# A change to a kernel

A Trainium2 kernel in raw Bass. Each change is traced through the code before it is run; then its result is given, and at the end why.

## The kernel

This version passes the check below. Parts that the changes do not touch are left out, as marked.

~~~python
from contextlib import ExitStack
import concourse.bass as bass
from concourse import mybir
F32 = mybir.dt.float32
F16 = mybir.dt.float16
BF16 = mybir.dt.bfloat16
U16 = mybir.dt.uint16
U32 = mybir.dt.uint32
ALU = mybir.AluOpType
ACT = mybir.ActivationFunctionType
AX = mybir.AxisListType
P = 128
FP8_MAX = 448.0
FP8_LEAST = 2.0 ** -6
AMAX_LEAST = 1e-12
LN_EPS = 1e-5
KEEP4 = 2.0 ** 20
EXPONENT = 0x7F800000
EXPONENT16 = 0x7F80
HALF16 = 0x0040
WEIGHT_TOP = 2.0 ** 14
WEIGHT_LEAST = 2.0 ** -100
Z_DOWN = 2.0 ** -9
def gated_block(nc, x_in, ctx_in, mask_in, g_xattn, g_ffn, U_in, V_in, W1_in, b1_in, W2_in, b2_in, out):
    B, S, D = x_in.shape
    K, _, R = U_in.shape
    KR = K * R
    T = S // P
    C = D // P
    E = KR // P
    assert T == C == E == 4 and D == KR == 512 and ctx_in.shape[1] == D
    W = T * D
    HW = W // 2
    with ExitStack() as stack:
        def sb(name, shape, dt=F32):
            return stack.enter_context(nc.sbuf_tensor(name, shape, dt))
        def sem(name):
            return stack.enter_context(nc.semaphore(name))
        x = sb("x", [P, B * T, D])
        xn = sb("xn", [P, B, W])
        cx = sb("cx", [P, B, W])
        xq = sb("xq", [P, T, D], F16)
        cq = sb("cq", [P, C, D], F16)
        xqT = sb("xqT", [P, C, S], F16)
        magic = sb("magic", [P, 2, W], BF16)
        shifted = sb("shifted", [P, 2, HW])
# ... lines 47 to 53 left out
        W1_hi, W1_lo = sb("W1_hi", [P, C, D], F16), sb("W1_lo", [P, C, D], F16)
        VT_hi, VT_lo = sb("VT_hi", [P, C, KR], F16), sb("VT_lo", [P, C, KR], F16)
        UT_hi, UT_lo = sb("UT_hi", [P, E, D], F16), sb("UT_lo", [P, E, D], F16)
        W1_raw, V_raw, VT32 = hT[:, :, :], z[:, :, :], z[:, :, :]
        U_raw = zT[:, :, :, :].rearrange("p a e s -> p (a e s)").bitcast(F32).rearrange("p (c q) -> p c q", q=KR)
        U_raw4 = U_raw.rearrange("p c (k r) -> p c k r", r=R)
        UT32 = xn[:, 0, :].rearrange("p (e d) -> p e d", d=D)
        tmask = sb("tmask", [P, B, D])
# ... lines 62 to 65 left out
        tgates = sb("tgates", [P, 2])
        ident = sb("ident", [P, P])
        ident16 = sb("ident16", [P, P], F16)
        ones = sb("ones", [3, P])
# ... lines 70 to 75 left out
        rstd = sb("rstd", [P, B + 1, T])
        nmr = sb("nmr", [P, B + 1, T])
        wsum = sb("wsum", [P, 3])
        wtop = sb("wtop", [3, 1])
        wdiag = sb("wdiag", [3, 3])
        wpow = sb("wpow", [P, 3])
        wup = sb("wup", [P, 3])
        wdown = sb("wdown", [P, 3])
        amax = sb("amax", [P, 2, B])
        amax2 = sb("amax2", [P, 2])
        atop = sb("atop", [2, 1])
        adiag = sb("adiag", [2, 2])
        aall = sb("aall", [P, 2])
        qrec = sb("qrec", [P, 2])
        qscale = sb("qscale", [P, 2])
        qscale20 = sb("qscale20", [P, 2])
# ... lines 92 to 94 left out
        top = sb("top", [P, T])
# ... lines 96 to 100 left out
        prod = [stack.enter_context(nc.psum_tensor(f"prod{t}", [P, 512], F32)) for t in range(4)]
        turn = [stack.enter_context(nc.psum_tensor(f"turn{n}", [P, 512], F32)) for n in range(3)]
        logits = stack.enter_context(nc.psum_tensor("logits", [P, 512], F32))
        top_turned, top_all = logits[:, 0:P], logits[:, P:2 * P]
        def turn_x(t):
            return turn[t % 3][:, :].bitcast(F16)[:, 0:D].rearrange("p (c s) -> p c s", s=P)
        def turn_z(t):
            return turn[(T + t) % 3][:, :].rearrange("p (c s) -> p c s", s=P)
        def turn_y(t):
            return turn[(2 * T + t) % 3][:, :].rearrange("p (c s) -> p c s", s=P)
        x_loaded = [sem(f"x_loaded{b}") for b in range(B)]
        ctx_loaded = [sem(f"ctx_loaded{b}") for b in range(B)]
        w_loaded = [sem(f"w_loaded{n}") for n in range(3)]
        small_loaded = sem("small_loaded")
        mask_loaded = sem("mask_loaded")
        out_stored = sem("out_stored")
        consts_ready = sem("consts_ready")
        ones_laid = sem("ones_laid")
        gates_ready = sem("gates_ready")
        w_summed = sem("w_summed")
        wtop_turned = sem("wtop_turned")
        wdiag_ready = sem("wdiag_ready")
        wall_ready = sem("wall_ready")
        wscale_ready = sem("wscale_ready")
        v_turned = sem("v_turned")
        v_out = sem("v_out")
        u_turned = sem("u_turned")
        u_out = sem("u_out")
        w_hi_ready = sem("w_hi_ready")
        w_lo_ready = sem("w_lo_ready")
        var_ready = sem("var_ready")
        root_ready = sem("root_ready")
        ln_ready = sem("ln_ready")
        xn_ready = sem("xn_ready")
        amax_ready = sem("amax_ready")
        atop_turned = sem("atop_turned")
        adiag_ready = sem("adiag_ready")
        aall_ready = sem("aall_ready")
        mask_added = sem("mask_added")
        tmask_ready = sem("tmask_ready")
        qscale_ready = sem("qscale_ready")
        x_scaled = sem("x_scaled")
        ctx_scaled = sem("ctx_scaled")
        xq_ready = sem("xq_ready")
        cq_ready = sem("cq_ready")
        xq_turned = sem("xq_turned")
        xqT_ready = sem("xqT_ready")
        attn_ready = sem("attn_ready")
        x1_ready = sem("x1_ready")
        y_ready = sem("y_ready")
        y_turned = sem("y_turned")
        y_hi_ready = sem("y_hi_ready")
        y_lo_ready = sem("y_lo_ready")
# ... lines 154 to 168 left out
        def _(sp):
            def load_x(b):
                sp.dma_start(x[:, b * T:(b + 1) * T, :],
                             x_in[b].rearrange("(t p) d -> p t d", p=P)).then_inc(x_loaded[b], 16)
            def load_ctx(b):
                sp.dma_start(cx[:, b, :].rearrange("p (c n) -> p c n", n=D),
                             ctx_in[b].rearrange("(c p) n -> p c n", p=P)).then_inc(ctx_loaded[b], 16)
            for b in range(B):
                load_x(b)
                load_ctx(b)
            sp.dma_start(W1_raw, W1_in.rearrange("(c p) e -> p c e", p=P)).then_inc(w_loaded[0], 16)
            sp.dma_start(V_raw, V_in.rearrange("k r d -> (k r) d").rearrange("(e p) d -> p e d", p=P))\
              .then_inc(w_loaded[1], 16)
            sp.dma_start(tmask[:, :, :].rearrange("p b d -> p (b d)"),
                         mask_in.rearrange("b o d -> o (b d)").to_broadcast([P, B * D])).then_inc(mask_loaded, 16)
            for c in range(C):
                sp.dma_start(U_raw4[:, c], U_in[:, c * P:(c + 1) * P, :].rearrange("k p r -> p k r"))\
                  .then_inc(w_loaded[2], 16)
            for b in range(B):
                for t in range(T):
                    sp.wait_ge(result_ready, T * b + t + 1)
                    sp.dma_start(out[b, t * P:(t + 1) * P, :], x[:, b * T + t, :]).then_inc(out_stored, 16)
            sp.wait_ge(out_stored, 16 * B * T)
        @block.gpsimd
        def _(pool):
            for m in (ident, ident16):
                nc.gpsimd.memset(m[:, :], 0.0).then_inc(ones_laid, 1)
            nc.gpsimd.memset(ones[:, :], 1.0)
            nc.gpsimd.memset(minus_half[:, :], -0.5)
# ... lines 198 to 202 left out
            def inverse_root(n, slot):
                pool.wait_ge(var_ready, n + 1)
                nc.gpsimd.tensor_tensor(root[:, slot, :], ve[:, slot, :], minus_half[:, :], ALU.pow)\
                  .then_inc(root_ready, 1)
            def add_mask(b):
                pool.wait_ge(xn_ready, b + 1)
                for t in range(T):
                    xt = x[:, b * T + t, :]
                    nc.gpsimd.tensor_tensor(xt, xt, tmask[:, b, :], ALU.add).then_inc(mask_added, 1)
            for b in range(B):
                inverse_root(b, b)
            pool.wait_ge(gates_ready, 1)
            pool.wait_ge(mask_loaded, 16)
            nc.gpsimd.tensor_scalar(tmask[:, :, :], tmask[:, :, :], tgates[:, 0:1], 1.0, ALU.mult, ALU.mult)\
              .then_inc(tmask_ready, 1)
            pool.wait_ge(tmask_ready, 1)
            add_mask(0)
            inverse_root(B, B)
            for b in range(1, B):
                add_mask(b)
                inverse_root(B + b, B)
        @block.scalar
        def _(act):
            act.dma_start(gates[:, 0:1], g_xattn.unsqueeze(0).to_broadcast([P, 1])).then_inc(small_loaded, 16)
            act.dma_start(gates[:, 1:2], g_ffn.unsqueeze(0).to_broadcast([P, 1])).then_inc(small_loaded, 16)
            act.dma_start(b2[:, :], b2_in.unsqueeze(0).to_broadcast([P, K])).then_inc(small_loaded, 16)
            act.dma_start(b1[:, :], b1_in.rearrange("(c p) -> p c", p=P),
                          allow_slow_non_contiguous=True).then_inc(small_loaded, 16)
            act.dma_start(W2[:, :, :], W2_in.rearrange("(c p) k -> p c k", p=P)).then_inc(small_loaded, 16)
            def norm_x(b):
                act.wait_ge(ln_ready, b + 1)
                for t in range(T):
                    last = nc.scalar.activation(xn[:, b, t * D:(t + 1) * D], x[:, b * T + t, :], ACT.Identity,
                                                bias=nmr[:, b, t:t + 1], scale=rstd[:, b, t:t + 1])
                last.then_inc(xn_ready, 1)
            def sum_abs(n, raw, junk):
                nc.scalar.activation(junk.bitcast(BF16), raw, ACT.Abs, accum_out=wsum[:, n:n + 1])\
                  .then_inc(w_summed, 1)
            def hi_part(n, hi, raw):
                act.wait_ge(w_summed, n + 1)
                nc.scalar.activation(hi[:, :, :], raw, ACT.Copy, scale=wup[:, n:n + 1]).then_inc(w_hi_ready, 1)
            def scale_half(b, which, h):
                if b:
                    act.wait_ge((xq_ready, cq_ready)[which], 2 * b)
                src = (xn, cx)[which][:, b, h * HW:(h + 1) * HW]
                nc.scalar.activation(magic[:, which, h * HW:(h + 1) * HW], src, ACT.Copy,
                                     scale=qscale20[:, which:which + 1])\
                  .then_inc((x_scaled, ctx_scaled)[which], 1)
                nc.scalar.activation(src, src, ACT.Copy, scale=qscale[:, which:which + 1])\
                  .then_inc((x_scaled, ctx_scaled)[which], 1)
            def turn_out_x(b, tiles=range(T)):
                for t in tiles:
                    act.wait_ge(xq_turned, T * b + t + 1)
                    nc.scalar.activation(xqT[:, :, t * P:(t + 1) * P], turn_x(t), ACT.Copy).then_inc(xqT_ready, 1)
            def norm_x1(b):
                act.wait_ge(ln_ready, B + b + 1)
                for t in range(T + 2):
                    if t < T:
                        nc.scalar.activation(y[:, t, :], x[:, b * T + t, :], ACT.Identity,
                                             bias=nmr[:, B, t:t + 1], scale=rstd[:, B, t:t + 1]).then_inc(y_ready, 1)
                    if t >= 2:
                        act.wait_ge(y_turned, T * b + t - 1)
                        nc.scalar.activation(yT_hi[:, :, (t - 2) * P:(t - 1) * P], turn_y(t - 2), ACT.Copy)\
                          .then_inc(y_hi_ready, 1)
            def relu_h(b, chunks):
                for c in chunks:
                    act.wait_ge(h_ready, C * b + c + 1)
                    nc.scalar.activation(hT[:, c, :], prod[c][:, :], ACT.Relu,
                                         bias=b1[:, c:c + 1], scale=wdown[:, 0:1]).then_inc(relu_ready, 1)
            def exp_low(b):
                act.wait_ge(low_ready, b + 1)
                nc.scalar.activation(ex[:, :, :], low[:, :, :], ACT.Exp).then_inc(ex_ready, 1)
            def hi_z(b):
                for t in range(T):
                    act.wait_ge(z_turned, T * b + t + 1)
                    nc.scalar.activation(zT_hi[:, :, t * P:(t + 1) * P], turn_z(t), ACT.Copy)\
                      .then_inc(z_hi_ready, 1)
            for b in range(B):
                norm_x(b)
            act.wait_ge(small_loaded, 5 * 16)
            nc.scalar.activation(tgates[:, :], gates[:, :], ACT.Tanh).then_inc(gates_ready, 1)
            act.wait_ge(w_loaded[0], 16)
            sum_abs(0, W1_raw, W1_hi[:, :, :])
            act.wait_ge(w_loaded[1], 16)
            sum_abs(1, V_raw, VT_hi[:, :, :])
            act.wait_ge(qscale_ready, 2)
            for which in (1, 0):
                for h in range(2):
                    scale_half(0, which, h)
            act.wait_ge(v_turned, C)
            act.wait_ge(w_summed, 2)
            for c in range(C):
                last = nc.scalar.activation(VT32[:, c, :], prod[c][:, :], ACT.Copy)
            last.then_inc(v_out, 1)
            act.wait_ge(w_loaded[2], 16 * C)
            sum_abs(2, U_raw, UT_hi[:, :, :])
            turn_out_x(0, (0, 1))
            turn_out_x(0, (2, 3))
            act.wait_ge(wscale_ready, 1)
            hi_part(0, W1_hi, W1_raw)
            act.wait_ge(xq_ready, 2)
            for e in range(E):
                act.wait_ge(u_turned, e + 1)
                nc.scalar.activation(UT32[:, e, :], prod[e][:, :], ACT.Copy).then_inc(u_out, 1)
            norm_x1(0)
            act.wait_ge(v_out, 1)
# ... lines 309 to 332 left out
        def _(dve):
            v = nc.vector
            done = [0]
            def link(ins):
                done[0] += 1
                ins.then_inc(dve_done, 1)
            def join(but=0):
                dve.wait_ge(dve_done, done[0] - but)
            def lo_part(n, lo, raw, hi):
                dve.wait_ge(w_hi_ready, n + 1)
                v.scalar_tensor_tensor(lo[:, :, :], raw, wup[:, n:n + 1], hi[:, :, :], ALU.mult, ALU.subtract)\
                 .then_inc(w_lo_ready, 1)
            def over_partitions(n, top, diag, turned, ready):
                dve.wait_ge(turned, 1)
                link(v.tensor_reduce(top[:, :], top_turned[0:n, :], AX.X, ALU.max))
                join()
                v.tensor_scalar(diag[:, :], ident[0:n, 0:n], top[:, :], None, ALU.mult).then_inc(ready, 1)
            def moments(b, slot):
                for t in range(T):
                    link(v.bn_stats(bn[:, t, :], x[:, b * T + t, :]))
                moments_end(slot)
            def moments_end(slot):
                for t in range(T):
                    join(T - 1)
                    link(v.bn_aggr(mv[:, slot, t, :], bn[:, t, :]))
                join()
                v.tensor_scalar(ve[:, slot, :], mv[:, slot, :, 1], LN_EPS, None, ALU.add).then_inc(var_ready, 1)
            def norms(n, slot):
                dve.wait_ge(root_ready, n + 1)
                dve.wait_ge(var_ready, n + 1)
                link(v.tensor_tensor(newt[:, :], root[:, slot, :], root[:, slot, :], ALU.mult))
                join()
                link(v.tensor_tensor(newt[:, :], newt[:, :], ve[:, slot, :], ALU.mult))
                join()
                link(v.tensor_scalar(newt[:, :], newt[:, :], -0.5, 1.5, ALU.mult, ALU.add))
                join()
                link(v.tensor_tensor(rstd[:, slot, :], root[:, slot, :], newt[:, :], ALU.mult))
                join()
                v.scalar_tensor_tensor(nmr[:, slot, :], mv[:, slot, :, 0], -1.0, rstd[:, slot, :],
                                       ALU.mult, ALU.mult).then_inc(ln_ready, 1)
            def x_max(b):
                dve.wait_ge(xn_ready, b + 1)
                link(v.tensor_reduce(amax[:, 0, b:b + 1], xn[:, b, :], AX.X, ALU.max, apply_absolute_value=True))
            def ctx_max(b):
                dve.wait_ge(ctx_loaded[b], 16)
                link(v.tensor_reduce(amax[:, 1, b:b + 1], cx[:, b, :], AX.X, ALU.max, apply_absolute_value=True))
            def quantise(dst, src, which, halves, scaled, count, ready):
                k = len(halves)
                part = [slice(h * HW, (h + 1) * HW) for h in halves]
                m = [magic[:, which, p] for p in part]
                for i in range(k):
                    dve.wait_ge(scaled, count + 2 * halves[i] + 1)
                    link(v.tensor_scalar(m[i].bitcast(U16), m[i].bitcast(U16), EXPONENT16, HALF16,
                                         ALU.bitwise_and, ALU.bitwise_or))
                least = 1.5 * FP8_LEAST * KEEP4
                for i in range(k):
                    join(k - 1)
                    dve.wait_ge(scaled, count + 2 * halves[i] + 2)
                    link(v.scalar_tensor_tensor(shifted[:, halves[i], :], m[i], least, src[:, part[i]],
                                                ALU.max, ALU.add))
                for i in range(k):
                    join(k - 1)
                    link(v.scalar_tensor_tensor(dst[:, part[i]], m[i], least, shifted[:, halves[i], :],
                                                ALU.max, ALU.subtract))
                for i in range(k):
                    join(k - 1 - i)
                    v.tensor_scalar(dst[:, part[i]], dst[:, part[i]], FP8_MAX, -FP8_MAX, ALU.min, ALU.max)\
                     .then_inc(ready, 1)
            xq2 = xq[:, :, :].rearrange("p t d -> p (t d)")
            cq2 = cq[:, :, :].rearrange("p c n -> p (c n)")
            def quantise_x(b, halves=(0, 1)):
                dve.wait_ge(xq_turned, T * b)
                quantise(xq2, xn[:, b, :], 0, halves, x_scaled, 4 * b, xq_ready)
            def quantise_ctx(b, halves=(0, 1)):
                dve.wait_ge(attn_ready, T * b)
                quantise(cq2, cx[:, b, :], 1, halves, ctx_scaled, 4 * b, cq_ready)
            def add_attn(b, t):
                dve.wait_ge(attn_ready, T * b + t + 1)
                dve.wait_ge(mask_added, T * b + t + 1)
                xt = x[:, b * T + t, :]
                v.scalar_tensor_tensor(xt, prod[t][:, :], undo_a[:, :], xt, ALU.mult, ALU.add)\
                 .then_inc(x1_ready, 1)
                dve.wait_ge(x1_ready, T * b + t + 1)
                link(v.bn_stats(bn[:, t, :], xt))
            def lo_y(b, t):
                dve.wait_ge(y_hi_ready, T * b + t + 1)
                here = slice(t * P, (t + 1) * P)
                v.tensor_tensor(yT_lo[:, :, here], turn_y(t), yT_hi[:, :, here], ALU.subtract)\
                 .then_inc(y_lo_ready, 1)
            def softmax_down(b):
                dve.wait_ge(logits_ready, b + 1)
                lg = logits[:, 0:T * K].rearrange("p (t k) -> p t k", k=K)
                link(v.tensor_tensor(logit[:, :, :], lg, b2[:, :].unsqueeze(1).to_broadcast([P, T, K]), ALU.add))
                join()
                link(v.tensor_reduce(top[:, :], logit[:, :, :], AX.X, ALU.max))
                join()
                v.tensor_tensor(low[:, :, :], logit[:, :, :], top[:, :].unsqueeze(2).to_broadcast([P, T, K]),
                                ALU.subtract).then_inc(low_ready, 1)
            def softmax_up(b):
                dve.wait_ge(ex_ready, b + 1)
                link(v.tensor_reduce(tot[:, :], ex[:, :, :], AX.X, ALU.add))
                join()
                link(v.reciprocal(rtot[:, :], tot[:, :]))
                join()
                link(v.tensor_tensor(alpha[:, :, :], ex[:, :, :], rtot[:, :].unsqueeze(2).to_broadcast([P, T, K]),
                                     ALU.mult))
                join()
            def weigh(b, t):
                dve.wait_ge(vy_ready, T * b + t + 1)
                if t == 0:
                    dve.wait_ge(z_turned, T * b)
                v.scalar_tensor_tensor(z[:, t, :].rearrange("p (k r) -> p k r", r=R),
                                       prod[t][:, :].rearrange("p (k r) -> p k r", r=R), Z_DOWN,
                                       alpha[:, t, :].unsqueeze(2).to_broadcast([P, K, R]),
                                       ALU.mult, ALU.mult).then_inc(z_ready, 1)
            def lo_z(b, t):
                dve.wait_ge(z_hi_ready, T * b + t + 1)
                here = slice(t * P, (t + 1) * P)
                v.tensor_tensor(zT_lo[:, :, here], turn_z(t), zT_hi[:, :, here], ALU.subtract)\
                 .then_inc(z_lo_ready, 1)
            def add_ffn(b, t):
                dve.wait_ge(o_ready, T * b + t + 1)
                xt = x[:, b * T + t, :]
                v.scalar_tensor_tensor(xt, prod[t][:, :], undo_o[:, :], xt, ALU.mult, ALU.add)\
                 .then_inc(result_ready, 1)
            for b in range(B):
                dve.wait_ge(x_loaded[b], 16)
                moments(b, b)
                if b:
                    x_max(b - 1)
                ctx_max(b)
                norms(b, b)
            x_max(B - 1)
            join()
            v.tensor_reduce(amax2[:, :], amax[:, :, :], AX.X, ALU.max).then_inc(amax_ready, 1)
            dve.wait_ge(consts_ready, 2)
            over_partitions(2, atop, adiag, atop_turned, adiag_ready)
            dve.wait_ge(aall_ready, 1)
            link(v.tensor_scalar(aall[:, :], top_all[:, 0:2], AMAX_LEAST, None, ALU.max))
            join()
            link(v.reciprocal(qrec[:, :], aall[:, :]))
            join()
            v.tensor_scalar(qscale20[:, :], qrec[:, :], -FP8_MAX, KEEP4, ALU.mult, ALU.mult).then_inc(qscale_ready, 1)
            v.tensor_scalar(qscale[:, :], qrec[:, :], -FP8_MAX, None, ALU.mult).then_inc(qscale_ready, 1)
            link(v.tensor_scalar(aall[:, :], aall[:, :], 1.0 / FP8_MAX, None, ALU.mult))
            dve.wait_ge(gates_ready, 1)
            join()
            link(v.tensor_tensor(undo_a[:, :], aall[:, 0:1], aall[:, 1:2], ALU.mult))
            join()
            link(v.tensor_tensor(undo_a[:, :], undo_a[:, :], tgates[:, 0:1], ALU.mult))
            quantise_ctx(0, (0,))
            quantise_ctx(0, (1,))
            quantise_x(0, (0,))
            over_partitions(3, wtop, wdiag, wtop_turned, wdiag_ready)
            quantise_x(0, (1,))
            dve.wait_ge(wall_ready, 1)
            link(v.tensor_scalar(wpow[:, :], top_all[:, 0:3], WEIGHT_LEAST, None, ALU.max))
            join()
            link(v.tensor_scalar(wpow[:, :].bitcast(U32), wpow[:, :].bitcast(U32), EXPONENT, None, ALU.bitwise_and))
            join()
            link(v.reciprocal(wup[:, :], wpow[:, :]))
            link(v.tensor_scalar(wdown[:, :], wpow[:, :], 1.0 / WEIGHT_TOP, None, ALU.mult))
            join()
            v.tensor_scalar(wup[:, :], wup[:, :], WEIGHT_TOP, None, ALU.mult).then_inc(wscale_ready, 1)
            add_attn(0, 0)
            add_attn(0, 1)
# ... lines 499 to 503 left out
            link(v.tensor_tensor(undo_o[:, :], undo_o[:, :], tgates[:, 1:2], ALU.mult))
            dve.wait_ge(wscale_ready, 1)
            norms(B, B)
            lo_part(0, W1_lo, W1_raw, W1_hi)
            for t in range(T):
                lo_y(0, t)
            lo_part(1, VT_lo, VT32, VT_hi)
            lo_part(2, UT_lo, UT32, UT_hi)
            for b in range(B):
                ahead = b + 1 < B
                if ahead:
# ... lines 515 to 534 left out
                    add_attn(b + 1, 3)
                    moments_end(B)
                    norms(B + b + 1, B)
                add_ffn(b, 0)
                add_ffn(b, 1)
                add_ffn(b, 2)
                if ahead:
# ... lines 542 to 545 left out
        def _(pe):
            mm, transpose = nc.tensor.matmul, nc.tensor.transpose
            def turn_tile(dst, src, eye):
                for c in range(4):
                    last = transpose(dst[:, c, :], src[:, c * P:(c + 1) * P], eye)
                return last
# ... lines 552 to 559 left out
                    last = mm(dst, a_lo(c), m_hi(c), start=False, stop=(c == 3))
                    next(between, None)
                return last
            def spread(src, n, top, diag, turned, wanted, ready, meanwhile=None):
                transpose(top_turned[0:n, :], src, ident[:, :]).then_inc(turned, 1)
                if meanwhile:
                    meanwhile()
                pe.wait_ge(wanted, 1)
                mm(top_all[:, 0:n], ones[0:n, :], diag[:, :], start=True, stop=True).then_inc(ready, 1)
            pe.wait_ge(consts_ready, 2)
            pe.wait_ge(w_loaded[1], 16)
            for c in range(C):
                for e in range(E):
                    last = transpose(prod[c][:, e * P:(e + 1) * P], V_raw[:, e, c * P:(c + 1) * P], ident[:, :])
                last.then_inc(v_turned, 1)
            pe.wait_ge(amax_ready, 1)
            spread(amax2[:, :], 2, atop, adiag, atop_turned, adiag_ready, aall_ready)
            def turn_xq(b, tiles=range(T)):
                for t in tiles:
                    pe.wait_ge(xq_ready, 2 * b + t // 2 + 1)
                    if t == 3:
                        pe.wait_ge(xqT_ready, T * b + 1)
                    elif b:
                        pe.wait_ge(y_lo_ready, T * (b - 1) + t + 2)
                    turn_tile(turn_x(t), xq[:, t, :], ident16[:, :]).then_inc(xq_turned, 1)
            def attend(b, t):
                if t == 0:
                    pe.wait_ge(cq_ready, 2 * b + 2)
                if b:
                    pe.wait_ge(z_ready, T * (b - 1) + t + 1)
                pe.wait_ge(xqT_ready, T * b + t + 1)
                for c in range(C):
                    last = mm(prod[t][:, :], xqT[:, c, t * P:(t + 1) * P], cq[:, c, :],
                              start=(c == 0), stop=(c == C - 1))
                last.then_inc(attn_ready, 1)
            def turn_y1(b, t):
                pe.wait_ge(y_ready, T * b + t + 1)
                if t == 3:
                    pe.wait_ge(y_lo_ready, T * b + 1)
                elif b:
                    pe.wait_ge(z_lo_ready, T * (b - 1) + t + 2)
                turn_tile(turn_y(t), y[:, t, :], ident[:, :]).then_inc(y_turned, 1)
            def hidden(b):
                pe.wait_ge(y_lo_ready, T * b + T)
                for e in range(C):
                    if b:
                        pe.wait_ge(result_ready, T * (b - 1) + e + 1)
                    cols = slice(e * P, (e + 1) * P)
                    three_pass(prod[e][:, :], lambda c: W1_hi[:, c, cols], lambda c: W1_lo[:, c, cols],
                               lambda c: yT_hi[:, c, :], lambda c: yT_lo[:, c, :]).then_inc(h_ready, 1)
            def v_products(b, t, between=()):
                rows = slice(t * P, (t + 1) * P)
                three_pass(prod[t][:, :], lambda c: yT_hi[:, c, rows], lambda c: yT_lo[:, c, rows],
                           lambda c: VT_hi[:, c, :], lambda c: VT_lo[:, c, :], between).then_inc(vy_ready, 1)
            def logit_products(b):
                for t in range(T):
                    for c in range(C):
                        last = mm(logits[:, t * K:(t + 1) * K], hT[:, c, t * P:(t + 1) * P], W2[:, c, :],
                                  start=(c == 0), stop=(c == C - 1))
                        if (t, c) == (T - 1, C - 1):
                            last.then_inc(logits_ready, 1)
                        if c % 2:
                            yield
            def turn_z1(b, t, ahead):
                pe.wait_ge(z_ready, T * b + t + 1)
                if t == 3:
                    pe.wait_ge(z_lo_ready, T * b + 1)
                elif ahead:
                    pe.wait_ge(xqT_ready, T * (b + 1) + t + 2)
                turn_tile(turn_z(t), z[:, t, :], ident[:, :]).then_inc(z_turned, 1)
            def o_products(b, t, ahead):
                pe.wait_ge(z_lo_ready, T * b + t + 1)
                if ahead:
                    pe.wait_ge(x1_ready, T * (b + 1) + t + 1)
                rows = slice(t * P, (t + 1) * P)
                three_pass(prod[t][:, :], lambda c: zT_hi[:, c, rows], lambda c: zT_lo[:, c, rows],
                           lambda c: UT_hi[:, c, :], lambda c: UT_lo[:, c, :]).then_inc(o_ready, 1)
            pe.wait_ge(v_out, 1)
            pe.wait_ge(w_summed, 3)
            pe.wait_ge(qscale_ready, 1)
            spread(wsum[:, :], 3, wtop, wdiag, wtop_turned, wdiag_ready, wall_ready, lambda: turn_xq(0, (0, 1)))
            attend(0, 0)
            attend(0, 1)
            turn_xq(0, (2, 3))
# ... lines 644 to 689 left out
_INS = ["x", "ctx_2048", "mask_Bx1xS2_ff0", "g_xattn", "g_ffn", "L0_ffn_U", "L0_ffn_V", "L0_ffn_W1", "L0_ffn_b1",
        "L0_ffn_W2", "L0_ffn_b2"]
def kernel(**inputs):
# ... lines 693 to 697 left out
    for name in _INS:
        a = np.ascontiguousarray(inputs[name])
        arrays[f"in_{name}"] = a
        args.append(nc.dram_tensor(f"in_{name}", a.shape, mybir.dt.from_np(a.dtype), kind="ExternalInput").ap())
    out = nc.dram_tensor("out", arrays["in_x"].shape, F32, kind="ExternalOutput").ap()
# ... lines 703 to 706 left out
~~~

## The check

Each version is built for the chip and then run in the instruction-level simulator with its race detector on. The run must end, and the outputs must be finite and agree with the reference within bounds. A version can fail by a data race, a semaphore race, a deadlock, NaN or inf, wrong values, a read of memory that it has not written, or a refusal by the build. The simulator fills memory that was never written with NaN and refuses most reads of bytes that still belong to an earlier tile.

## Change 1, to the kernel above

~~~diff
--- before.py
+++ after.py
@@ -17,6 +17,7 @@
 KEEP4 = 2.0 ** 20
 EXPONENT = 0x7F800000
 EXPONENT16 = 0x7F80
+LEAST16 = 1.5 * FP8_LEAST * KEEP4
 HALF16 = 0x0040
 WEIGHT_TOP = 2.0 ** 14
 WEIGHT_LEAST = 2.0 ** -100
@@ -54,6 +55,8 @@
         W1_hi, W1_lo = sb("W1_hi", [P, C, D], F16), sb("W1_lo", [P, C, D], F16)
         VT_hi, VT_lo = sb("VT_hi", [P, C, KR], F16), sb("VT_lo", [P, C, KR], F16)
         UT_hi, UT_lo = sb("UT_hi", [P, E, D], F16), sb("UT_lo", [P, E, D], F16)
+        xq2 = xq[:, :, :].rearrange("p t d -> p (t d)")
+        cq2 = cq[:, :, :].rearrange("p c n -> p (c n)")
         W1_raw, V_raw, VT32 = hT[:, :, :], z[:, :, :], z[:, :, :]
         U_raw = zT[:, :, :, :].rearrange("p a e s -> p (a e s)").bitcast(F32).rearrange("p (c q) -> p c q", q=KR)
         U_raw4 = U_raw.rearrange("p c (k r) -> p c k r", r=R)
@@ -83,8 +86,7 @@
         wdown = sb("wdown", [P, 3])
         amax = sb("amax", [P, 2, B])
         amax2 = sb("amax2", [P, 2])
-        atop = sb("atop", [2, 1])
-        adiag = sb("adiag", [2, 2])
+        atop = [sb("atop_x", [1, 1]), sb("atop_ctx", [1, 1])]
         aall = sb("aall", [P, 2])
         qrec = sb("qrec", [P, 2])
         qscale = sb("qscale", [P, 2])
@@ -101,17 +103,20 @@
         prod = [stack.enter_context(nc.psum_tensor(f"prod{t}", [P, 512], F32)) for t in range(4)]
         turn = [stack.enter_context(nc.psum_tensor(f"turn{n}", [P, 512], F32)) for n in range(3)]
         logits = stack.enter_context(nc.psum_tensor("logits", [P, 512], F32))
-        top_turned, top_all = logits[:, 0:P], logits[:, P:2 * P]
+        top_bank = [turn[0], turn[1], logits]
+        turned_at, all_at = slice(0, P), slice(P, P + 1)
         def turn_x(t):
             return turn[t % 3][:, :].bitcast(F16)[:, 0:D].rearrange("p (c s) -> p c s", s=P)
         def turn_z(t):
             return turn[(T + t) % 3][:, :].rearrange("p (c s) -> p c s", s=P)
         def turn_y(t):
             return turn[(2 * T + t) % 3][:, :].rearrange("p (c s) -> p c s", s=P)
+        x_begun = sem("x_begun")
         x_loaded = [sem(f"x_loaded{b}") for b in range(B)]
         ctx_loaded = [sem(f"ctx_loaded{b}") for b in range(B)]
         w_loaded = [sem(f"w_loaded{n}") for n in range(3)]
         small_loaded = sem("small_loaded")
+        mask_begun = sem("mask_begun")
         mask_loaded = sem("mask_loaded")
         out_stored = sem("out_stored")
         consts_ready = sem("consts_ready")
@@ -126,28 +131,32 @@
         v_out = sem("v_out")
         u_turned = sem("u_turned")
         u_out = sem("u_out")
+        w_scaled = sem("w_scaled")
         w_hi_ready = sem("w_hi_ready")
         w_lo_ready = sem("w_lo_ready")
         var_ready = sem("var_ready")
         root_ready = sem("root_ready")
         ln_ready = sem("ln_ready")
         xn_ready = sem("xn_ready")
-        amax_ready = sem("amax_ready")
-        atop_turned = sem("atop_turned")
-        adiag_ready = sem("adiag_ready")
-        aall_ready = sem("aall_ready")
+        amax_ready = [sem("amax_x_ready"), sem("amax_ctx_ready")]
+        atop_turned = [sem("atop_x_turned"), sem("atop_ctx_turned")]
+        atop_ready = [sem("atop_x_ready"), sem("atop_ctx_ready")]
+        aall_ready = [sem("aall_x_ready"), sem("aall_ctx_ready")]
         mask_added = sem("mask_added")
         tmask_ready = sem("tmask_ready")
-        qscale_ready = sem("qscale_ready")
+        qscale_ready = [sem("qscale_x_ready"), sem("qscale_ctx_ready")]
         x_scaled = sem("x_scaled")
         ctx_scaled = sem("ctx_scaled")
+        shifted_ready = sem("shifted_ready")
+        grid_ready = sem("grid_ready")
         xq_ready = sem("xq_ready")
         cq_ready = sem("cq_ready")
         xq_turned = sem("xq_turned")
         xqT_ready = sem("xqT_ready")
         attn_ready = sem("attn_ready")
         x1_ready = sem("x1_ready")
-        y_ready = sem("y_ready")
+        y_even_ready = sem("y_even_ready")
+        y_odd_ready = sem("y_odd_ready")
         y_turned = sem("y_turned")
         y_hi_ready = sem("y_hi_ready")
         y_lo_ready = sem("y_lo_ready")
@@ -173,17 +182,23 @@
             def load_ctx(b):
                 sp.dma_start(cx[:, b, :].rearrange("p (c n) -> p c n", n=D),
                              ctx_in[b].rearrange("(c p) n -> p c n", p=P)).then_inc(ctx_loaded[b], 16)
-            for b in range(B):
+            for t in range(0, T, 2):
+                sp.dma_start(x[:, t:t + 2, :], x_in[0, t * P:(t + 2) * P, :].rearrange("(t p) d -> p t d", p=P))\
+                  .then_inc(x_loaded[0] if t else x_begun, 16)
+            for b in range(1, B):
                 load_x(b)
-                load_ctx(b)
+                load_ctx(b - 1)
+            load_ctx(B - 1)
+            sp.dma_start(tmask[:, 0, :], mask_in[0].to_broadcast([P, D])).then_inc(mask_begun, 16)
             sp.dma_start(W1_raw, W1_in.rearrange("(c p) e -> p c e", p=P)).then_inc(w_loaded[0], 16)
             sp.dma_start(V_raw, V_in.rearrange("k r d -> (k r) d").rearrange("(e p) d -> p e d", p=P))\
               .then_inc(w_loaded[1], 16)
-            sp.dma_start(tmask[:, :, :].rearrange("p b d -> p (b d)"),
-                         mask_in.rearrange("b o d -> o (b d)").to_broadcast([P, B * D])).then_inc(mask_loaded, 16)
             for c in range(C):
                 sp.dma_start(U_raw4[:, c], U_in[:, c * P:(c + 1) * P, :].rearrange("k p r -> p k r"))\
                   .then_inc(w_loaded[2], 16)
+            sp.dma_start(tmask[:, 1:, :].rearrange("p b d -> p (b d)"),
+                         mask_in[1:].rearrange("b o d -> o (b d)").to_broadcast([P, (B - 1) * D]))\
+              .then_inc(mask_loaded, 16)
             for b in range(B):
                 for t in range(T):
                     sp.wait_ge(result_ready, T * b + t + 1)
@@ -209,15 +224,37 @@
                 for t in range(T):
                     xt = x[:, b * T + t, :]
                     nc.gpsimd.tensor_tensor(xt, xt, tmask[:, b, :], ALU.add).then_inc(mask_added, 1)
+            def grid(n, part, which, dst):
+                pool.wait_ge(shifted_ready, n + 1)
+                nc.gpsimd.tensor_tensor(dst[:, part], magic[:, which, part], shifted[:, n % 2, :], ALU.subtract)\
+                  .then_inc(grid_ready, 1)
+            def lo_part(n, lo, raw, hi):
+                pool.wait_ge(w_hi_ready, n + 1)
+                nc.gpsimd.tensor_scalar(raw, raw, wup[:, n:n + 1], 1.0, ALU.mult, ALU.mult).then_inc(w_scaled, 1)
+                pool.wait_ge(w_scaled, n + 1)
+                nc.gpsimd.tensor_tensor(lo[:, :, :], raw, hi[:, :, :], ALU.subtract).then_inc(w_lo_ready, 1)
+            def scale_mask(b):
+                nc.gpsimd.tensor_scalar(tmask[:, b, :], tmask[:, b, :], tgates[:, 0:1], 1.0, ALU.mult, ALU.mult)\
+                  .then_inc(tmask_ready, 1)
             for b in range(B):
                 inverse_root(b, b)
             pool.wait_ge(gates_ready, 1)
-            pool.wait_ge(mask_loaded, 16)
-            nc.gpsimd.tensor_scalar(tmask[:, :, :], tmask[:, :, :], tgates[:, 0:1], 1.0, ALU.mult, ALU.mult)\
-              .then_inc(tmask_ready, 1)
+            pool.wait_ge(mask_begun, 16)
+            scale_mask(0)
             pool.wait_ge(tmask_ready, 1)
             add_mask(0)
+            halves = [slice(0, HW), slice(HW, W)]
+            grid(0, halves[0], 1, cq2)
+            grid(1, halves[1], 1, cq2)
+            grid(2, halves[1], 0, xq2)
+            lo_part(0, W1_lo, W1_raw, W1_hi)
             inverse_root(B, B)
+            lo_part(1, VT_lo, VT32, VT_hi)
+            lo_part(2, UT_lo, UT32, UT_hi)
+            pool.wait_ge(mask_loaded, 16)
+            for b in range(1, B):
+                scale_mask(b)
+            pool.wait_ge(tmask_ready, B)
             for b in range(1, B):
                 add_mask(b)
                 inverse_root(B + b, B)
@@ -257,9 +294,9 @@
             def norm_x1(b):
                 act.wait_ge(ln_ready, B + b + 1)
                 for t in range(T + 2):
-                    if t < T:
+                    if t < T and t % 2 == 0:
                         nc.scalar.activation(y[:, t, :], x[:, b * T + t, :], ACT.Identity,
-                                             bias=nmr[:, B, t:t + 1], scale=rstd[:, B, t:t + 1]).then_inc(y_ready, 1)
+                                             bias=nmr[:, B, t:t + 1], scale=rstd[:, B, t:t + 1]).then_inc(y_even_ready, 1)
                     if t >= 2:
                         act.wait_ge(y_turned, T * b + t - 1)
                         nc.scalar.activation(yT_hi[:, :, (t - 2) * P:(t - 1) * P], turn_y(t - 2), ACT.Copy)\
@@ -277,25 +314,29 @@
                     act.wait_ge(z_turned, T * b + t + 1)
                     nc.scalar.activation(zT_hi[:, :, t * P:(t + 1) * P], turn_z(t), ACT.Copy)\
                       .then_inc(z_hi_ready, 1)
-            for b in range(B):
-                norm_x(b)
+            norm_x(0)
+            norm_x(1)
             act.wait_ge(small_loaded, 5 * 16)
             nc.scalar.activation(tgates[:, :], gates[:, :], ACT.Tanh).then_inc(gates_ready, 1)
+            norm_x(2)
+            norm_x(3)
             act.wait_ge(w_loaded[0], 16)
             sum_abs(0, W1_raw, W1_hi[:, :, :])
             act.wait_ge(w_loaded[1], 16)
             sum_abs(1, V_raw, VT_hi[:, :, :])
-            act.wait_ge(qscale_ready, 2)
-            for which in (1, 0):
-                for h in range(2):
-                    scale_half(0, which, h)
+            act.wait_ge(qscale_ready[1], 2)
+            scale_half(0, 1, 0)
+            scale_half(0, 1, 1)
+            act.wait_ge(qscale_ready[0], 2)
+            scale_half(0, 0, 1)
+            scale_half(0, 0, 0)
+            act.wait_ge(w_loaded[2], 16 * C)
+            sum_abs(2, U_raw, UT_hi[:, :, :])
             act.wait_ge(v_turned, C)
             act.wait_ge(w_summed, 2)
             for c in range(C):
                 last = nc.scalar.activation(VT32[:, c, :], prod[c][:, :], ACT.Copy)
             last.then_inc(v_out, 1)
-            act.wait_ge(w_loaded[2], 16 * C)
-            sum_abs(2, U_raw, UT_hi[:, :, :])
             turn_out_x(0, (0, 1))
             turn_out_x(0, (2, 3))
             act.wait_ge(wscale_ready, 1)
@@ -338,17 +379,25 @@
                 ins.then_inc(dve_done, 1)
             def join(but=0):
                 dve.wait_ge(dve_done, done[0] - but)
-            def lo_part(n, lo, raw, hi):
-                dve.wait_ge(w_hi_ready, n + 1)
-                v.scalar_tensor_tensor(lo[:, :, :], raw, wup[:, n:n + 1], hi[:, :, :], ALU.mult, ALU.subtract)\
-                 .then_inc(w_lo_ready, 1)
-            def over_partitions(n, top, diag, turned, ready):
-                dve.wait_ge(turned, 1)
-                link(v.tensor_reduce(top[:, :], top_turned[0:n, :], AX.X, ALU.max))
-                join()
-                v.tensor_scalar(diag[:, :], ident[0:n, 0:n], top[:, :], None, ALU.mult).then_inc(ready, 1)
+            def top_x_or_ctx(which):
+                dve.wait_ge(atop_turned[which], 1)
+                v.tensor_reduce(atop[which][:, :], top_bank[which][0:1, turned_at], AX.X, ALU.max)\
+                 .then_inc(atop_ready[which], 1)
+            def scales(which):
+                here = slice(which, which + 1)
+                dve.wait_ge(aall_ready[which], 1)
+                link(v.tensor_scalar(aall[:, here], top_bank[which][:, all_at], AMAX_LEAST, None, ALU.max))
+                join()
+                link(v.reciprocal(qrec[:, here], aall[:, here]))
+                join()
+                v.tensor_scalar(qscale20[:, here], qrec[:, here], -FP8_MAX, KEEP4, ALU.mult, ALU.mult)\
+                 .then_inc(qscale_ready[which], 1)
+                v.tensor_scalar(qscale[:, here], qrec[:, here], -FP8_MAX, None, ALU.mult)\
+                 .then_inc(qscale_ready[which], 1)
             def moments(b, slot):
                 for t in range(T):
+                    if (b, t) == (0, 2):
+                        dve.wait_ge(x_loaded[0], 16)
                     link(v.bn_stats(bn[:, t, :], x[:, b * T + t, :]))
                 moments_end(slot)
             def moments_end(slot):
@@ -376,7 +425,11 @@
             def ctx_max(b):
                 dve.wait_ge(ctx_loaded[b], 16)
                 link(v.tensor_reduce(amax[:, 1, b:b + 1], cx[:, b, :], AX.X, ALU.max, apply_absolute_value=True))
-            def quantise(dst, src, which, halves, scaled, count, ready):
+            def all_max(which):
+                join()
+                v.tensor_reduce(amax2[:, which:which + 1], amax[:, which, :], AX.X, ALU.max)\
+                 .then_inc(amax_ready[which], 1)
+            def quantise(dst, src, which, halves, scaled, count, ready, slot=0):
                 k = len(halves)
                 part = [slice(h * HW, (h + 1) * HW) for h in halves]
                 m = [magic[:, which, p] for p in part]
@@ -384,28 +437,43 @@
                     dve.wait_ge(scaled, count + 2 * halves[i] + 1)
                     link(v.tensor_scalar(m[i].bitcast(U16), m[i].bitcast(U16), EXPONENT16, HALF16,
                                          ALU.bitwise_and, ALU.bitwise_or))
-                least = 1.5 * FP8_LEAST * KEEP4
                 for i in range(k):
                     join(k - 1)
                     dve.wait_ge(scaled, count + 2 * halves[i] + 2)
-                    link(v.scalar_tensor_tensor(shifted[:, halves[i], :], m[i], least, src[:, part[i]],
+                    link(v.scalar_tensor_tensor(shifted[:, slot + i, :], m[i], LEAST16, src[:, part[i]],
                                                 ALU.max, ALU.add))
                 for i in range(k):
                     join(k - 1)
-                    link(v.scalar_tensor_tensor(dst[:, part[i]], m[i], least, shifted[:, halves[i], :],
+                    link(v.scalar_tensor_tensor(dst[:, part[i]], m[i], LEAST16, shifted[:, slot + i, :],
                                                 ALU.max, ALU.subtract))
                 for i in range(k):
                     join(k - 1 - i)
                     v.tensor_scalar(dst[:, part[i]], dst[:, part[i]], FP8_MAX, -FP8_MAX, ALU.min, ALU.max)\
                      .then_inc(ready, 1)
-            xq2 = xq[:, :, :].rearrange("p t d -> p (t d)")
-            cq2 = cq[:, :, :].rearrange("p c n -> p (c n)")
+            def begin_grid(n, part, which):
+                scaled = (x_scaled, ctx_scaled)[which]
+                m = magic[:, which, part]
+                at = (0, 2, 0)[n]
+                dve.wait_ge(scaled, at + 1)
+                link(v.tensor_scalar(m.bitcast(U16), m.bitcast(U16), EXPONENT16, HALF16,
+                                     ALU.bitwise_and, ALU.bitwise_or))
+                join()
+                link(v.tensor_scalar(m, m, LEAST16, None, ALU.max))
+                join()
+                dve.wait_ge(scaled, at + 2)
+                if n >= 2:
+                    dve.wait_ge(grid_ready, n - 1)
+                v.tensor_tensor(shifted[:, n % 2, :], m, (xn, cx)[which][:, 0, part], ALU.add)\
+                 .then_inc(shifted_ready, 1)
+            def end_grid(n, part, dst, ready):
+                dve.wait_ge(grid_ready, n + 1)
+                v.tensor_scalar(dst[:, part], dst[:, part], FP8_MAX, -FP8_MAX, ALU.min, ALU.max).then_inc(ready, 1)
             def quantise_x(b, halves=(0, 1)):
                 dve.wait_ge(xq_turned, T * b)
                 quantise(xq2, xn[:, b, :], 0, halves, x_scaled, 4 * b, xq_ready)
             def quantise_ctx(b, halves=(0, 1)):
                 dve.wait_ge(attn_ready, T * b)
-                quantise(cq2, cx[:, b, :], 1, halves, ctx_scaled, 4 * b, cq_ready)
+                quantise(cq2, cx[:, b, :], 1, halves, ctx_scaled, 4 * b, cq_ready, halves[0])
             def add_attn(b, t):
                 dve.wait_ge(attn_ready, T * b + t + 1)
                 dve.wait_ge(mask_added, T * b + t + 1)
@@ -414,6 +482,11 @@
                  .then_inc(x1_ready, 1)
                 dve.wait_ge(x1_ready, T * b + t + 1)
                 link(v.bn_stats(bn[:, t, :], xt))
+            def odd_y(b):
+                dve.wait_ge(ln_ready, B + b + 1)
+                for t in range(1, T, 2):
+                    v.tensor_scalar(y[:, t, :], x[:, b * T + t, :], rstd[:, B, t:t + 1], nmr[:, B, t:t + 1],
+                                    ALU.mult, ALU.add).then_inc(y_odd_ready, 1)
             def lo_y(b, t):
                 dve.wait_ge(y_hi_ready, T * b + t + 1)
                 here = slice(t * P, (t + 1) * P)
@@ -456,37 +529,44 @@
                 v.scalar_tensor_tensor(xt, prod[t][:, :], undo_o[:, :], xt, ALU.mult, ALU.add)\
                  .then_inc(result_ready, 1)
             for b in range(B):
-                dve.wait_ge(x_loaded[b], 16)
+                dve.wait_ge(x_loaded[b] if b else x_begun, 16)
                 moments(b, b)
                 if b:
                     x_max(b - 1)
-                ctx_max(b)
                 norms(b, b)
+                if b:
+                    ctx_max(b - 1)
+            ctx_max(B - 1)
+            all_max(1)
             x_max(B - 1)
-            join()
-            v.tensor_reduce(amax2[:, :], amax[:, :, :], AX.X, ALU.max).then_inc(amax_ready, 1)
-            dve.wait_ge(consts_ready, 2)
-            over_partitions(2, atop, adiag, atop_turned, adiag_ready)
-            dve.wait_ge(aall_ready, 1)
-            link(v.tensor_scalar(aall[:, :], top_all[:, 0:2], AMAX_LEAST, None, ALU.max))
-            join()
-            link(v.reciprocal(qrec[:, :], aall[:, :]))
-            join()
-            v.tensor_scalar(qscale20[:, :], qrec[:, :], -FP8_MAX, KEEP4, ALU.mult, ALU.mult).then_inc(qscale_ready, 1)
-            v.tensor_scalar(qscale[:, :], qrec[:, :], -FP8_MAX, None, ALU.mult).then_inc(qscale_ready, 1)
+            all_max(0)
+            top_x_or_ctx(1)
+            top_x_or_ctx(0)
+            scales(1)
+            scales(0)
+            dve.wait_ge(qscale_ready[0], 2)
             link(v.tensor_scalar(aall[:, :], aall[:, :], 1.0 / FP8_MAX, None, ALU.mult))
             dve.wait_ge(gates_ready, 1)
             join()
             link(v.tensor_tensor(undo_a[:, :], aall[:, 0:1], aall[:, 1:2], ALU.mult))
             join()
             link(v.tensor_tensor(undo_a[:, :], undo_a[:, :], tgates[:, 0:1], ALU.mult))
-            quantise_ctx(0, (0,))
-            quantise_ctx(0, (1,))
-            quantise_x(0, (0,))
-            over_partitions(3, wtop, wdiag, wtop_turned, wdiag_ready)
-            quantise_x(0, (1,))
+            halves = [slice(0, HW), slice(HW, W)]
+            begin_grid(0, halves[0], 1)
+            begin_grid(1, halves[1], 1)
+            end_grid(0, halves[0], cq2, cq_ready)
+            begin_grid(2, halves[1], 0)
+            end_grid(1, halves[1], cq2, cq_ready)
+            dve.wait_ge(grid_ready, 2)
+            quantise(xq2, xn[:, 0, :], 0, (0,), x_scaled, 2, xq_ready, slot=1)
+            dve.wait_ge(wtop_turned, 1)
+            link(v.tensor_reduce(wtop[:, :], top_bank[2][0:3, turned_at], AX.X, ALU.max))
+            dve.wait_ge(consts_ready, 2)
+            join()
+            v.tensor_scalar(wdiag[:, :], ident[0:3, 0:3], wtop[:, :], None, ALU.mult).then_inc(wdiag_ready, 1)
+            end_grid(2, halves[1], xq2, xq_ready)
             dve.wait_ge(wall_ready, 1)
-            link(v.tensor_scalar(wpow[:, :], top_all[:, 0:3], WEIGHT_LEAST, None, ALU.max))
+            link(v.tensor_scalar(wpow[:, :], top_bank[2][:, P:P + 3], WEIGHT_LEAST, None, ALU.max))
             join()
             link(v.tensor_scalar(wpow[:, :].bitcast(U32), wpow[:, :].bitcast(U32), EXPONENT, None, ALU.bitwise_and))
             join()
@@ -504,11 +584,9 @@
             link(v.tensor_tensor(undo_o[:, :], undo_o[:, :], tgates[:, 1:2], ALU.mult))
             dve.wait_ge(wscale_ready, 1)
             norms(B, B)
-            lo_part(0, W1_lo, W1_raw, W1_hi)
+            odd_y(0)
             for t in range(T):
                 lo_y(0, t)
-            lo_part(1, VT_lo, VT32, VT_hi)
-            lo_part(2, UT_lo, UT32, UT_hi)
             for b in range(B):
                 ahead = b + 1 < B
                 if ahead:
@@ -535,6 +613,7 @@
                     add_attn(b + 1, 3)
                     moments_end(B)
                     norms(B + b + 1, B)
+                    odd_y(b + 1)
                 add_ffn(b, 0)
                 add_ffn(b, 1)
                 add_ffn(b, 2)
@@ -560,20 +639,24 @@
                     last = mm(dst, a_lo(c), m_hi(c), start=False, stop=(c == 3))
                     next(between, None)
                 return last
-            def spread(src, n, top, diag, turned, wanted, ready, meanwhile=None):
-                transpose(top_turned[0:n, :], src, ident[:, :]).then_inc(turned, 1)
-                if meanwhile:
-                    meanwhile()
-                pe.wait_ge(wanted, 1)
-                mm(top_all[:, 0:n], ones[0:n, :], diag[:, :], start=True, stop=True).then_inc(ready, 1)
+            def spread_max(which):
+                pe.wait_ge(amax_ready[which], 1)
+                transpose(top_bank[which][0:1, turned_at], amax2[:, which:which + 1], ident[:, :])\
+                    .then_inc(atop_turned[which], 1)
+            def spread_max_end(which):
+                pe.wait_ge(atop_ready[which], 1)
+                mm(top_bank[which][:, all_at], ones[0:1, :], atop[which][:, :], start=True, stop=True)\
+                    .then_inc(aall_ready[which], 1)
             pe.wait_ge(consts_ready, 2)
             pe.wait_ge(w_loaded[1], 16)
             for c in range(C):
                 for e in range(E):
                     last = transpose(prod[c][:, e * P:(e + 1) * P], V_raw[:, e, c * P:(c + 1) * P], ident[:, :])
                 last.then_inc(v_turned, 1)
-            pe.wait_ge(amax_ready, 1)
-            spread(amax2[:, :], 2, atop, adiag, atop_turned, adiag_ready, aall_ready)
+            spread_max(1)
+            spread_max(0)
+            spread_max_end(1)
+            spread_max_end(0)
             def turn_xq(b, tiles=range(T)):
                 for t in tiles:
                     pe.wait_ge(xq_ready, 2 * b + t // 2 + 1)
@@ -593,7 +676,7 @@
                               start=(c == 0), stop=(c == C - 1))
                 last.then_inc(attn_ready, 1)
             def turn_y1(b, t):
-                pe.wait_ge(y_ready, T * b + t + 1)
+                pe.wait_ge((y_even_ready, y_odd_ready)[t % 2], T // 2 * b + t // 2 + 1)
                 if t == 3:
                     pe.wait_ge(y_lo_ready, T * b + 1)
                 elif b:
@@ -636,8 +719,10 @@
                            lambda c: UT_hi[:, c, :], lambda c: UT_lo[:, c, :]).then_inc(o_ready, 1)
             pe.wait_ge(v_out, 1)
             pe.wait_ge(w_summed, 3)
-            pe.wait_ge(qscale_ready, 1)
-            spread(wsum[:, :], 3, wtop, wdiag, wtop_turned, wdiag_ready, wall_ready, lambda: turn_xq(0, (0, 1)))
+            transpose(top_bank[2][0:3, turned_at], wsum[:, :], ident[:, :]).then_inc(wtop_turned, 1)
+            turn_xq(0, (0, 1))
+            pe.wait_ge(wdiag_ready, 1)
+            mm(top_bank[2][:, P:P + 3], ones[:, :], wdiag[:, :], start=True, stop=True).then_inc(wall_ready, 1)
             attend(0, 0)
             attend(0, 1)
             turn_xq(0, (2, 3))
~~~

### Trace

1. Hunks, in order.
- `LEAST16` becomes a module constant; `xq2`, `cq2` move to the outer scope; `atop` becomes two [1,1] tiles and `adiag` goes.
- `top_bank = [turn[0], turn[1], logits]` replaces the slices of `logits`.
- New semaphores: `x_begun`, `mask_begun`, `w_scaled`, `shifted_ready`, `grid_ready`, `atop_ready`; the amax, atop, aall and qscale ones come in pairs, `y_ready` splits in even and odd.
- SP: x[0] in two DMAs, ctx loads one batch later, mask in two DMAs.
- Pool: `grid` 0 to 2, three `lo_part`, `scale_mask` per batch.
- ACT: even y tiles only; `norm_x(2)`, `norm_x(3)` after Tanh; scale waits split, x half 1 before half 0; `sum_abs(2)` earlier.
- DVE: separate ctx and x maxima and scales, `begin_grid`/`end_grid`, `slot`, `odd_y`; `lo_part` goes.
- PE: `spread_max` pairs, inline weight spread, `turn_y1` waits on two semaphores, wait on `qscale_ready` removed.

2. Loads. For t=0, `x_begun` covers x tiles 0,1; for t=2, `x_loaded[0]` covers 2,3. `moments(0,0)` waits `x_begun` first, then `x_loaded[0]` at `(b, t) == (0, 2)`. ACT and Pool reach x[0] through `ln_ready` and `xn_ready`, after all four `bn_stats`. The sequence x1, ctx0, x2, ctx1, x3, ctx2, ctx3 signals one semaphore per transfer. Each semaphore gets one DMA, so no early sum of two transfers can satisfy a wait.

3. Mask. `tmask[:, 0, :]` is guarded by `mask_begun`, `tmask[:, 1:, :]` by `mask_loaded`; the bytes are disjoint. `tmask_ready` reaches 1 before `add_mask(0)` and B before `add_mask(1)`. `norm_x(2)` and `norm_x(3)` imply B=4; the x shape is not printed, but "r4" and the code do not contradict it. `add_mask(b)` still waits `xn_ready` b+1.

4. Could the first DVE loop deadlock? b=1: `x_max(0)` needs `xn_ready` 1, from `norm_x(0)` after `norms(0,0)`. b=3: `x_max(2)` needs `xn_ready` 3, from `norm_x(2)` after Tanh, which waits only for small DMAs. Pool serves the inverse roots right after its constants, before the gates, mask and `grid` work. Closed by `ln_ready` 3 arriving in trip b=2.

5. Maxima. `all_max(1)` joins the ctx reductions; `all_max(0)` joins x. They write columns 1 and 0 of `amax2`; PE may read column 1 while column 0 is written, disjoint bytes. Transposes put [1,128] into `turn[1]`, then `turn[0]`.

6. Can DVE and PE meet in one bank? PE writes `turn[1][:, P:P+1]` after `atop_ready[1]`, hence after the reduce read `turn[1]`. The DVE reduce at that time is on `turn[0]`. The matmul into `turn[0]` waits `atop_ready[0]`; `scales(1)` then reads `turn[1]`. Banks differ each time, as the Trainium skill (PSUM page) demands. The matmul's K is 1, `ones[0:1,:]` times `atop` [1,1], filling all 128 partitions of one column. `consts_ready` 2 precedes it on PE.

7. The removed `pe.wait_ge(qscale_ready, 1)`: who keeps `turn_xq(0,0)` off `turn[0]` while `scales(0)` reads it? `turn_xq` waits `xq_ready` 1, whose DVE chain starts from ACT scaling after `qscale_ready[0]` 2. Tile 1 into `turn[1]` is covered likewise. The `wsum` transpose now goes to an untouched `logits` bank, so it needs no such wait. The matmul to columns 128..130 waits `wdiag_ready`, after the reduce.

8. `aall`: `scales` links and joins write and reciprocal per column; `qscale20` and `qscale` read `qrec` only. The in-place multiply of both columns follows those joins.

9. ACT scaling counts. ctx: half 0 gives 1,2; half 1 gives 3,4; `at=(0,2,0)` gives waits 1,2 for n=0 and 3,4 for n=1. x: half 1 first gives 1,2, matching n=2; half 0 gives 3,4, and `quantise(..., (0,), x_scaled, 2, ...)` waits 3,4. Correct pairing. Later batches start at 4b as before.

10. `shifted` slots. n=0 slot 0, n=1 slot 1, n=2 slot 0 after `grid_ready` 1. `quantise` uses slot 1 after `grid_ready` 2, so `grid(1)` has read it. `grid(2)` reads slot 0 until `grid_ready` 3, which `end_grid(2)` waits for before any later quantise. With `quantise_x(b,(1,))` slot 0 would be reused, but `join(0)` precedes the write.

11. Values. `magic` after masking is 1.5·2^e, positive; LEAST16 = 1.5·2^14 is exact in BF16, so the in-place `max` loses nothing. Shifted = m + (−x); Pool computes m − shifted, the sign of the former expression. The subtraction lands in FP16 and `end_grid` clamps it. Joins separate the mask, max and add.

12. `xq_ready`: half 0 increments first, half 1 second; tiles 0,1 need 1, tiles 2,3 need 2. That agrees. `UT32` overwrites `xn[:,0]` after `xq_ready` 2, later than both reads of xn. `cq_ready` 1 and 2 come from `end_grid(0)` and `end_grid(1)`, after the Pool reads of magic.

13. Pool `lo_part`: it overwrites raw. Does anybody still read it? n=0: `hi_part` is done at `w_hi_ready` 1. n=1, 2: raw is `VT32` in z and `UT32` in xn, with the ACT writer before its `w_hi_ready`. `wup` is a power of two, so the scaled raw is exact; `w_scaled` separates write from read. `wup` itself reaches Pool through `wscale_ready` and ACT.

14. Consumers of lo: `y_lo_ready` from DVE no longer implies `W1_lo`. Visible `hidden` waits `y_lo_ready` and, for b > 0, `result_ready`; any wait on `w_lo_ready` must lie in omitted lines, such as PE lines 644 to 689. `w_lo_ready` has no printed waiter, so one presumably exists there; the content is not guessed. It also decides ordering of hT and z reuse. This stays the open risk.

15. Pool queue order. `lo_part(0)` waits `w_hi_ready` 1, from `hi_part(0)` after `wscale_ready`, which needs `end_grid(2)`, already served. Then `inverse_root(B,B)` frees `norms(B,B)`. Formerly DVE waited for `w_hi_ready` 3 before any `add_attn(1, ·)`, so that count does not depend on masks 1 to 3. No cycle appears.

16. `sum_abs(2)` ahead of the VT32 copies: U's DMAs need nothing from ACT; `w_summed` only grows on one engine, and `w_summed` 2 still covers the V sum. PE's wait for 3 is met sooner.

17. y tiles. `turn_y1` waits even 1, odd 1, even 2, odd 2 (+2b), in order. `odd_y(0)` stands before `lo_y(0,·)`, so tile 1 is available before ACT needs `y_turned` 2. For b+1, may DVE overwrite y[:,1] early? `lo_y(b,3)` waited `y_hi_ready`, which follows `y_turned` 4b+4. `odd_y` waits `ln_ready`, and its two pointer scalars are both FP32. `add_ffn` later overwrites x only after `o_ready`, downstream of y_odd.

18. Removed waits: `consts_ready` on DVE now stands before `wdiag`, the first use of ident. Pool operands are all SBUF and start at partition 0; mixed BF16/FP32 inputs on Pool are new, and the Trainium skill does not say they are barred.

19. Weighing: no printed line yields a fault. The riskiest new access is DVE's overwrite of slots 0 and 1 of `shifted` while Pool reads; `grid_ready, n - 1` and `grid_ready, 2` close it. The unprinted `w_lo_ready` waits leave some doubt. The forecast is a pass.

Verdict before the run: it passes the check (chance of passing: 79 in 100).

### Result

The version passed the check.

## Why change 1 passed

A near version failed with a data race:

~~~text
PsumBankConflict: PSUM bank conflict (core 0): PE WRITE(logits) and the earlier DVE READ(logits) both use PSUM bank 7, partitions 0-31, and nothing orders them: the earlier instruction is DVE instruction #67 and engine PE is only synchronized with DVE instructions through #66.
Prior Instruction I-562 : DVE TensorReduce wait:S[atop_ctx_turned]>=1 out=[dt.float32@atop_ctx_set:[[1, 1], [1, 1]]] in=[dt.float32@logits_set+128:[[512, 1], [1, 128]]] op=AluOpType.max axis=AxisListType.X  update:S[atop_ctx_ready]++1
[cut]
~~~

From that version to this one (the hunks that bear on the fault; 3 others are left out):

~~~diff
--- before.py
+++ after.py
@@ -104,6 +104,6 @@
         turn = [stack.enter_context(nc.psum_tensor(f"turn{n}", [P, 512], F32)) for n in range(3)]
         logits = stack.enter_context(nc.psum_tensor("logits", [P, 512], F32))
-        turned_at, all_at = [slice(n * P, (n + 1) * P) for n in range(3)], [slice(384, 385), slice(385, 386),
-                                                                            slice(386, 389)]
+        top_bank = [turn[0], turn[1], logits]
+        turned_at, all_at = slice(0, P), slice(P, P + 1)
         def turn_x(t):
             return turn[t % 3][:, :].bitcast(F16)[:, 0:D].rearrange("p (c s) -> p c s", s=P)
@@ -382,10 +382,10 @@
             def top_x_or_ctx(which):
                 dve.wait_ge(atop_turned[which], 1)
-                v.tensor_reduce(atop[which][:, :], logits[0:1, turned_at[which]], AX.X, ALU.max)\
+                v.tensor_reduce(atop[which][:, :], top_bank[which][0:1, turned_at], AX.X, ALU.max)\
                  .then_inc(atop_ready[which], 1)
             def scales(which):
                 here = slice(which, which + 1)
                 dve.wait_ge(aall_ready[which], 1)
-                link(v.tensor_scalar(aall[:, here], logits[:, all_at[which]], AMAX_LEAST, None, ALU.max))
+                link(v.tensor_scalar(aall[:, here], top_bank[which][:, all_at], AMAX_LEAST, None, ALU.max))
                 join()
                 link(v.reciprocal(qrec[:, here], aall[:, here]))
@@ -642,9 +642,9 @@
             def spread_max(which):
                 pe.wait_ge(amax_ready[which], 1)
-                transpose(logits[0:1, turned_at[which]], amax2[:, which:which + 1], ident[:, :])\
+                transpose(top_bank[which][0:1, turned_at], amax2[:, which:which + 1], ident[:, :])\
                     .then_inc(atop_turned[which], 1)
             def spread_max_end(which):
                 pe.wait_ge(atop_ready[which], 1)
-                mm(logits[:, all_at[which]], ones[0:1, :], atop[which][:, :], start=True, stop=True)\
+                mm(top_bank[which][:, all_at], ones[0:1, :], atop[which][:, :], start=True, stop=True)\
                     .then_inc(aall_ready[which], 1)
             pe.wait_ge(consts_ready, 2)
~~~

The closest danger is the pair `spread_max(1)` then `spread_max(0)`. The transpose for x waits only `amax_ready[0]`, which `all_max(0)` raises, and DVE's next instruction is the ctx `tensor_reduce` of `top_x_or_ctx(1)`. Nothing orders the x transpose against that read. The line `top_bank = [turn[0], turn[1], logits]` makes this harmless: PE writes `turn[0]` while DVE reads `turn[1]`.

The near version kept both in `logits`, at disjoint columns. Its message names DVE #67, the reduce that waits `atop_ctx_turned`, as the earlier reader, and says PE is synchronized only through #66. With B = 4 the DVE program puts `all_max(0)` at #66. The PE writer's line is cut, but the x transpose is the only PE write to `logits` after the wait on `amax_ready[0]` and before the wait on `atop_ready[1]`, which would cover #67.

The deciding rule is in the message and on the Trainium skill's PSUM page: engines collide by bank and 32-partition quadrant, disjoint columns included.

The other overlaps also fall in different banks: the ctx matmul writes `turn[1]` beside the x reduce on `turn[0]`, and the x matmul writes `turn[0]` beside `scales(1)` on `turn[1]`. Within one bank, `atop_ready[which]` and `aall_ready[which]` order reduce, matmul and read. The kernel before the change used one transpose for both maxima, and its matmul waited `adiag_ready`. The chip was not run.

The trace in hindsight. The forecast was right. Steps 5 and 6 decided it: step 5 places the transposes in `turn[1]` and `turn[0]`, and step 6 concludes that the banks differ. Step 6 tests the matmuls but never names the pair behind the near version's message, the x transpose against the ctx reduce. Steps 14 and 15 leaned on left-out lines: no waiter on `w_lo_ready` is printed, and only part of ACT's order of `hi_part` is. The pass settles for the simulator that these lines order the Pool-made low parts, and that the build takes the BF16 and FP32 mix of step 18.

To carry over. When one PE and DVE exchange is split into two that overlap, pair each PE write with every DVE read that its wait does not cover, and compare PSUM banks and quadrants, not columns.
